# A change to a kernel

A Trainium2 kernel in raw Bass. Each change is traced through the code before it is run; then its result is given, and at the end why.

## The inputs

From the reference program:

~~~python
kernel_name = 'mk_seq_preln_d1_jaxref_r4_2e23f5'
_drawn_inputs = setup_inputs
def setup_inputs(seed: int=0):
    np.random.seed(seed)
    _w = jnp.asarray
    def _L0_attn_setup():
        import jax, jax.numpy as jnp
        import numpy as np
        B, T, D_MODEL, D_STATE = (8, 512, 256, 64)
        key = jax.random.key(seed)
        ks = jax.random.split(key, 10)
        def lecun(k, shape):
            fan_in = shape[0]
            return jax.random.normal(k, shape, dtype=jnp.float32) / jnp.sqrt(jnp.float32(fan_in))
        return {'x': jax.random.normal(ks[0], (B, T, D_MODEL), dtype=jnp.float32), 'W_in': lecun(ks[1], (D_MODEL, D_STATE)), 'b_in': jnp.zeros((D_STATE,), dtype=jnp.float32), 'W_gate': lecun(ks[2], (D_MODEL, D_MODEL)), 'b_gate': jnp.zeros((D_MODEL,), dtype=jnp.float32), 'W_out': lecun(ks[3], (D_MODEL, D_MODEL)), 'b_out': jnp.zeros((D_MODEL,), dtype=jnp.float32), 'A': lecun(ks[4], (D_STATE, D_STATE)) * 0.1, 'Bm': lecun(ks[5], (D_STATE, D_STATE)), 'C': lecun(ks[6], (D_MODEL, D_STATE)), 'D': lecun(ks[7], (D_MODEL, D_STATE))}
    _L0_attn_in = _L0_attn_setup()
    def _L0_ffn_setup():
        import jax, jax.numpy as jnp
        import numpy as np
        B, T, D, E = (4, 256, 256, 8)
        HD = 4 * D
        key = jax.random.key(seed)
        k1, k2, k3, k4 = jax.random.split(key, 4)
        std = 0.5 * D ** (-0.5)
        bound = 3.0 ** 0.5 * std
        x = jax.random.normal(k1, (B, T, D), dtype=jnp.float32)
        router_w = jax.random.normal(k2, (E, D), dtype=jnp.float32) * 0.02
        expert_fc = jax.random.uniform(k3, (E, D, HD), dtype=jnp.float32, minval=-bound, maxval=bound)
        expert_proj = jax.random.normal(k4, (E, D, HD), dtype=jnp.float32) * 0.02
        return {'x': x, 'router_w': router_w, 'expert_fc': expert_fc, 'expert_proj': expert_proj}
    _L0_ffn_in = _L0_ffn_setup()
    _d = {'L0_attn_x': _L0_attn_in['x'], 'L0_attn_W_in': _L0_attn_in['W_in'], 'L0_attn_b_in': _L0_attn_in['b_in'], 'L0_attn_W_gate': _L0_attn_in['W_gate'], 'L0_attn_b_gate': _L0_attn_in['b_gate'], 'L0_attn_W_out': _L0_attn_in['W_out'], 'L0_attn_b_out': _L0_attn_in['b_out'], 'L0_attn_A': _L0_attn_in['A'], 'L0_attn_Bm': _L0_attn_in['Bm'], 'L0_attn_C': _L0_attn_in['C'], 'L0_attn_D': _L0_attn_in['D'], 'L0_ffn_router_w': _L0_ffn_in['router_w'], 'L0_ffn_expert_fc': _L0_ffn_in['expert_fc'], 'L0_ffn_expert_proj': _L0_ffn_in['expert_proj']}
    _x0 = _d['L0_attn_x']
    _d['L0_attn_x'] = jax.random.normal(jax.random.fold_in(jax.random.key(seed), 1), (2, 2048, 256), dtype=_x0.dtype)
    del _x0
    return _d
def setup_inputs(seed=0):
    import zlib
    import numpy as np
    out = dict(_drawn_inputs(seed))
    spreads = {'L0_attn_b_in': (0.0, 0.1), 'L0_attn_b_gate': (0.0, 0.324), 'L0_attn_b_out': (0.0, 0.1)}
    factors = {}
    for name, (base, spread) in spreads.items():
        noise = np.random.default_rng([zlib.crc32(name.encode()), seed]).standard_normal(out[name].shape)
        drawn = base * np.exp(spread * noise) if base else spread * noise
        out[name] = jnp.asarray(drawn.astype(out[name].dtype))
    for name, factor in factors.items():
        out[name] = (out[name] * factor).astype(out[name].dtype)
    return out
~~~

## The kernel

This version passes the check below. Parts that the changes do not touch are left out, as marked.

~~~python
from contextlib import ExitStack
import concourse.bass as bass
from concourse import mybir
ALU = mybir.AluOpType
ACT = mybir.ActivationFunctionType
F32 = mybir.dt.float32
F32R = mybir.dt.float32r
I32 = mybir.dt.int32
# ... lines 9 to 19 stand in the diff
    NJ = P
    L = T // NJ
# ... lines 22 to 28 stand in the diff
    WC = KC * HD + HC * D
    EPS = 1e-5
# ... lines 31 to 34 left out
    with ExitStack() as ctx:
        def sem(name):
            return ctx.enter_context(nc.semaphore(name))
        def allocator(stack):
            def sb(name, shape, dt=F32):
                return stack.enter_context(nc.sbuf_tensor(name, shape, dt))
            return sb
        sb = allocator(ctx)
        rows = sb("rows", [P, NB, L, ROW])
# ... lines 44 to 47 left out
        ident = sb("ident", [P, P])
        ones = sb("ones", [P, P])
        tri = sb("tri", [P, P])
        eps_s = sb("eps_s", [P, 1])
# ... lines 52 to 54 left out
        prob = sb("prob", [P, NR, NE])
        pick = sb("pick", [P, NR, NE])
        onehot = sb("onehot", [P, NR, NE])
        count = [sb(f"count{n}", [P, NR, NE]) for n in range(2)]
# ... lines 59 to 64 stand in the diff
        base = sb("base", [P, NE])
        bounds = sb("bounds", [P, NE + 1], I32)
# ... lines 67 to 74 left out
        fetched = sb("fetched", [P, 2, ROW])
# ... lines 76 to 82 left out
        xe = gate_cols[:, 14 * TT:16 * TT].rearrange("p (h d) -> p h d", h=2)
        slot_v = gate_cols[:, 0:NR * NSLOT].rearrange("p (r s) -> p r s", r=NR)
        mixer = ExitStack()
        sb = allocator(mixer)
        hu = sb("hu", [P, L, BC])
# ... lines 88 to 117 stand in the diff
        var_sum = sb("var_sum", [P, L, NB])
        neg_mean = sb("neg_mean", [P, L, NB])
        var = sb("var", [P, L, NB])
        std = sb("std", [P, L, NB])
        rstd = sb("rstd", [P, L, NB])
# ... lines 123 to 128 left out
        sb = allocator(ctx)
        hid_h = sb("hid_h", [P, HC, TT], F32R)
        hid_l = sb("hid_l", [P, HC, TT], F32R)
        wh1 = sb("wh1", [P, WC], F32R)
        wl1 = sb("wl1", [P, WC], F32R)
# ... lines 134 to 143 stand in the diff
        s_const = sem("s_const")
        s_split = sem("s_split")
        s_pmm = sem("s_pmm")
# ... lines 147 to 152 stand in the diff
        s_xn = sem("s_xn")
        s_xt = sem("s_xt")
# ... lines 155 to 157 left out
        s_us = sem("s_us")
        s_g = sem("s_g")
        s_gs = sem("s_gs")
        s_e = sem("s_e")
# ... lines 162 to 171 left out
        s_x1 = sem("s_x1")
        s_bn = sem("s_bn")
        s_mv = sem("s_mv")
# ... lines 175 to 184 stand in the diff
        s_cnt = sem("s_cnt")
        s_hot = sem("s_hot")
# ... lines 187 to 204 left out
        s_res = sem("s_res")
        s_out = sem("s_out")
# ... lines 207 to 214 stand in the diff
                engine.wait_ge(s, value)
            engine.sem_inc(s_tick, 1)
        @block.sync
# ... lines 218 to 242 stand in the diff
            for q in range(4):
                sp.wait_ge(s_nm, (q + 1) * QI)
                sp.wait_ge(s_rc, (q + 1) * QI)
                sp.dma_start(scratch_rows[:, :, q * QI:(q + 1) * QI, :],
                             rows[:, :, q * QI:(q + 1) * QI, :]).then_inc(s_st, 16)
            with sp.Fori(0, NE - 1) as e:
                sp.wait_ge(s_wsd, e + 1)
# ... lines 250 to 255 left out
        def _(pool):
# ... lines 257 to 262 left out
            pool.wait_ge(s_const, 3)
            pool.tensor_copy(powers[:, L, :], ident[0:S, 0:S]).then_inc(s_const, 1)
            pool.memset(eps_s[:], EPS).then_inc(s_const, 1)
            pool.affine_select(out=tri[:], in_=ones[:], compare_op=ALU.is_gt, fill=0.0, base=0,
                               pattern=[[1, P]], channel_multiplier=-1).then_inc(s_const, 1)
            pool.iota(prefer[:], pattern=[[-1, NE]], base=NE, channel_multiplier=0,
                      allow_small_or_imprecise_dtypes=True).then_inc(s_const, 1)
            pool.iota(lane[:], pattern=[[1, P]], base=0, channel_multiplier=0,
# ... lines 271 to 282 stand in the diff
                    c = slice(n * HALF, (n + 1) * HALF)
                    pool.tensor_scalar(wh[par][:, c], wraw[:, c], 1.0, 0.0, ALU.mult, ALU.add).then_inc(s_wsh, 1)
            def low_weights(par, nth):
                pool.wait_ge(s_wsh, (nth + 1) * 2)
                c = slice(HALF, WC)
                pool.tensor_tensor(wl[par][:, c], wraw[:, c], wh[par][:, c].bitcast(F32),
                                   ALU.subtract).then_inc(s_wsp, 1)
            with pool.Fori(0, L) as i:
                pool.wait_ge(s_xn, i + 1)
                for b in range(NB):
# ... lines 293 to 298 stand in the diff
            pool.wait_ge(s_st, 16 * 4)
            pool.wait_ge(s_out, 32)
            def fetch(t):
                pool.tensor_copy(id_in[:], ids[:, bass.ds(t * 2, 2)]).then_inc(s_idc, 1)
# ... lines 303 to 348 left out
        def _(act):
            def copies(n, pairs):
                act.wait_ge(s_pmm, n)
                for dst, src in pairs:
                    last = act.copy(dst, src)
                last.then_inc(s_pcp, 1)
            for n, m in enumerate((1, 2, 4, 8)):
                new = bank[5][0:S, 0:m * S]
                pairs = [(powers[:, L - 2 * m:L - m, :].rearrange("p k s -> p (k s)"), new),
                         (pow_t[:, n, :], bank[2][0:S, 0:S])]
# ... lines 359 to 377 stand in the diff
                    act.wait_ge(s_g, i - 1)
                act.copy(xt_h[:, par, :, :].rearrange("p k c -> p (k c)"), bank[par][:, :]).then_inc(s_xth, 1)
            def block_a(i, par, free, more=True):
# ... lines 381 to 405 stand in the diff
                    act.copy(hu[0:S, bass.ds(i + 1, 1), 0:NJ].rearrange("p o c -> p (o c)"),
                             bank[2][0:S, 0:NJ]).then_inc(s_hs0, 1)
                if upto == 4 * L or 1 <= upto < L + 1:
                    act.wait_ge(s_mv, i)
                    if upto >= 3:
# ... lines 411 to 430 stand in the diff
                act.copy(xe_h[:].rearrange("p k c -> p (k c)"), bank[4][:, :]).then_inc(s_xeh, 1)
# ... lines 432 to 452 left out
        def _(pe):
            def three_pass(dst, lhs, rhs, start, stop):
                pe.matmul(dst, lhs[1], rhs[0], start=start, stop=False)
                pe.matmul(dst, lhs[0], rhs[1], start=False, stop=False)
                return pe.matmul(dst, lhs[0], rhs[0], start=False, stop=stop)
# ... lines 458 to 465 stand in the diff
                one(bank[5][0:S, 0:m * S], tr, powers[:, L - m:L, :].rearrange("p k s -> p (k s)"))
                one(bank[2][0:S, 0:S], powers[:, L - m, :], tr).then_inc(s_pmm, 1)
# ... lines 468 to 490 stand in the diff
                        last = pe.transpose(bank[par][:, k * BC + b * NJ:k * BC + (b + 1) * NJ],
                                            src[:, par, b, k * P:(k + 1) * P], ident[:])
                last.then_inc(done, 1)
            def turn_a(i, par, free):
                pe.wait_ge(s_xn, i + 1)
                if free:
                    pe.wait_ge(s_xtl, i - 1)
                turn(xn, par, s_xt)
            def block_a(i, par, nth):
                pe.wait_ge(s_xtl, i + 1)
# ... lines 501 to 508 stand in the diff
                for m in range(KC):
                    for k in range(KC):
                        w = (w_gate_h[:, k, m * P:(m + 1) * P], w_gate_l[:, k, m * P:(m + 1) * P])
                        last = three_pass(bank[3 + par][:, m * BC:(m + 1) * BC], w, xs(k), k == 0, k == KC - 1)
# ... lines 513 to 538 stand in the diff
            for r in range(4):
# ... lines 540 to 547 left out
            def block_b(i, par, upto=4 * L):
                live = lambda lo, hi: upto == 4 * L or lo <= upto < hi
# ... lines 550 to 569 left out
                if live(1, L + 1):
                    pe.wait_ge(s_yg, i)
                    if upto >= 2:
# ... lines 573 to 601 stand in the diff
            one(bank[0][:, 0:NE], tri[:], total)
            one(bank[1][:, 0:NE], ones[:], total).then_inc(s_cnt, 1)
            for r in range(NR):
                if r % (NR // 2) == 0:
                    pe.wait_ge(s_hot, 1 + r // (NR // 2))
# ... lines 607 to 619 left out
            with pe.Fori(0, NE // 2) as q:
                for par in range(2):
# ... lines 622 to 625 left out
                    with pe.Fori(first, end) as t:
# ... lines 627 to 651 left out
                            last = project(c)
# ... lines 653 to 682 stand in the diff
                for b in range(NB):
                    last = dve.tensor_scalar(xn[:, par, b, :],
                                             rows[:, b, bass.ds(i, 1), 0:D].rearrange("p o d -> p (o d)"),
                                             neg_mean[:, bass.ds(i, 1), b], rstd[:, bass.ds(i, 1), b],
                                             ALU.add, ALU.mult)
                last.then_inc(s_xn, 1)
            def low1(i, par):
                dve.wait_ge(s_xth, i + 1)
# ... lines 691 to 709 stand in the diff
            dve.tensor_copy(sums_t[:], bank67[:, :, 0:S]).then_inc(s_ecp, 1)
            for b in range(NB):
                dve.wait_ge(s_cmm, b + 1)
                dve.tensor_copy(carry[:, 0, b, :], bank[b][0:S, 0:NJ]).then_inc(s_ccp, 1)
# ... lines 714 to 736 left out
            def block_b(i, par, upto=4 * L):
                live = lambda lo, hi: upto == 4 * L or lo <= upto < hi
                if live(0, L - 1):
                    dve.wait_ge(s_h, i + 1)
                    dve.tensor_copy(hu[0:S, bass.ds(i + 1, 1), NJ:BC].rearrange("p o c -> p (o c)"),
                                    bank67[0:S, 1, 0:NJ]).then_inc(s_hs1, 1)
                if live(0, L):
# ... lines 744 to 746 left out
                    dve.tensor_tensor(yg[:, par, :, :], bank[3 + par][:, :].rearrange("p (m c) -> p m c", m=KC),
                                      gate[:, :, bass.ds(i, 1), :].rearrange("p m o c -> p m (o c)"),
# ... lines 749 to 770 stand in the diff
                                            rows[:, b, bass.ds(i - 1, 1), 0:D].rearrange("p o d -> p (o d)"))
                    last.then_inc(s_bn, 1)
                    wait_apart(dve, (s_bn, i))
                    for b in range(NB):
# ... lines 775 to 787 stand in the diff
                block_b(i, i % 2, i)
            chain = [0]
            def link(ins):
                chain[0] += 1
                ins.then_inc(s_rt, 1)
                dve.wait_ge(s_rt, chain[0])
            def over_e(v):
# ... lines 795 to 803 stand in the diff
            link(dve.tensor_reduce(rsum[:], prob[:], AX_X, ALU.add))
# ... lines 805 to 851 left out
            dve.tensor_scalar(ids[:], bank[2][:, 0:NSLOT], float(NTOK), None, ALU.add).then_inc(s_ids, 1)
            def prepare(t):
                dve.wait_ge(s_in, t * 32 + 32)
# ... lines 855 to 862 stand in the diff
                dve.tensor_tensor(xe_l[:].rearrange("p k c -> p (k c)"), bank[4][:, :],
                                  xe_h[:].rearrange("p k c -> p (k c)").bitcast(F32), ALU.subtract).then_inc(s_xel, 1)
# ... lines 865 to 910 left out
def kernel(**inputs):
# ... lines 912 to 915 left out
    g = {k: _np.asarray(v) for k, v in inputs.items()}
# ... lines 917 to 936 stand in the diff
    nc = _bacc.Bacc("TRN2", target_bir_lowering=False, num_devices=1)
    arrays, args = {}, []
    for name, a in lay.items():
        a = _np.ascontiguousarray(a)
        arrays[f"{name}_dram"] = a
        args.append(nc.dram_tensor(f"{name}_dram", a.shape, _mybir.dt.from_np(a.dtype), kind="ExternalInput").ap())
    nb, t, d = lay["x_in"].shape
    args.append(nc.dram_tensor("out_dram", (nb * t, d), _mybir.dt.float32, kind="ExternalOutput").ap())
# ... lines 945 to 947 left out
~~~

## The check

Each version is built for the chip and then run in the instruction-level simulator with its race detector on. The run must end, and the outputs must be finite and agree with the reference within bounds. A version can fail by a data race, a semaphore race, a deadlock, NaN or inf, wrong values, a read of memory that it has not written, or a refusal by the build. The simulator fills memory that was never written with NaN and refuses most reads of bytes that still belong to an earlier tile.

## Change 1, to the kernel above

~~~diff
--- before.py
+++ after.py
@@ -9,11 +9,10 @@
 U32 = mybir.dt.uint32
 AX_X = mybir.AxisListType.X
 P = 128
-def ssm_moe_kernel(nc, x, w_in, b_in, w_gate, b_gate, w_out, b_out, a_mat, ab_t, b_mat, c_t, d_t,
-                   router_t, fc, proj, out):
+def ssm_moe_kernel(nc, x, w_mix, w_gate, w_out, w_out_t, b_out, bias_cols, a_mat, ab, ab_t, cd_t, fc, proj, out):
     NB, T, D = x.shape
     S = a_mat.shape[0]
-    NE = router_t.shape[1]
+    NE = fc.shape[0]
     HD = fc.shape[3]
     KC = D // P
     HC = HD // P
@@ -22,7 +21,8 @@
     NR = NB * L
     NTOK = NB * T
     BC = NB * NJ
-    ROW = D + 2
+    CM, CS = D + NE, D + NE + 1
+    ROW = D + NE + 2
     TT = 2 * P
     NT = NTOK // TT + NE - 1
     NSLOT = 2 * (NT + 2)
@@ -59,6 +59,7 @@
         rmax = sb("rmax", [P, NR])
         rsum = sb("rsum", [P, NR])
         prefer = sb("prefer", [P, NE])
+        sums_r = sb("sums_r", [P, 2, NE])
         tiles_i = sb("tiles_i", [P, NE], I32)
         tiles = sb("tiles", [P, NE])
         ends = [sb(f"ends{n}", [P, NE]) for n in range(2)]
@@ -88,30 +89,29 @@
         xn = sb("xn", [P, 2, NB, D])
         xt_h = sb("xt_h", [P, 2, KC, BC], F32R)
         xt_l = sb("xt_l", [P, 2, KC, BC], F32R)
-        x2t = sb("x2t", [P, 2, KC, BC])
-        u_rows = sb("u_rows", [S, 2, BC])
+        mix = sb("mix", [P, 2, BC])
         yg = sb("yg", [P, 2, KC, BC])
-        w_in_s = sb("w_in_s", [P, KC, 2 * S])
-        w_in_h = sb("w_in_h", [P, KC, 2 * S], F32R)
-        w_in_l = sb("w_in_l", [P, KC, 2 * S], F32R)
+        w_mix_s = sb("w_mix_s", [P, KC, 2 * S])
+        w_mix_h = sb("w_mix_h", [P, KC, 2 * S], F32R)
+        w_mix_l = sb("w_mix_l", [P, KC, 2 * S], F32R)
         w_gate_s = sb("w_gate_s", [P, KC, D])
         w_gate_h = sb("w_gate_h", [P, KC, D], F32R)
         w_gate_l = sb("w_gate_l", [P, KC, D], F32R)
-        w_out_s = sb("w_out_s", [P, KC, D])
-        router_s = sb("router_s", [P, KC, NE])
-        b_in_s = sb("b_in_s", [P, 1])
-        b_gate_s = sb("b_gate_s", [P, KC])
+        w_ext = sb("w_ext", [P, KC, D + NE])
+        w_out_t_s = sb("w_out_t_s", [P, KC, D])
+        bias_s = sb("bias_s", [P, 1 + 2 * KC])
+        b_out_m = sb("b_out_m", [P, KC, P])
         b_out_s = sb("b_out_s", [P, D])
         ab_t_s = sb("ab_t_s", [S, 2 * S])
-        c_t_s = sb("c_t_s", [S, D])
-        d_t_s = sb("d_t_s", [P, D])
+        cd_t_s = sb("cd_t_s", [P, D])
         ycat = sb("ycat", [P, D])
         step_w = sb("step_w", [P, S])
         powers = sb("powers", [S, L + 1, S])
         pow_t = sb("pow_t", [S, 4, S])
         carry_w = sb("carry_w", [S, 10, S])
         carry_t = sb("carry_t", [S, 5, S])
-        chunk_w = sb("chunk_w", [S, L, S])
+        chunk_w = sb("chunk_w", [P, L, S])
+        router_term = sb("router_term", [P, NR, NE])
         stats = sb("stats", [P, L, NB, 6])
         mean_sum = sb("mean_sum", [P, L, NB])
         mean_dif = sb("mean_dif", [P, L, NB])
@@ -134,10 +134,13 @@
         wh, wl = [wh0, wh1], [wl0, wl1]
         lo_hot = wh1[:, 0:NR * P].rearrange("p (r c) -> p r c", r=NR)
         slot_r = wl1[:, 0:NR * NSLOT].rearrange("p (r s) -> p r s", r=NR)
-        bank = [ctx.enter_context(nc.psum_tensor(f"bank{n}", [P, 512], F32)) for n in range(6)]
+        bank01 = ctx.enter_context(nc.psum_tensor("bank01", [P, 2, 512], F32))
+        bank = [bank01[:, 0, :], bank01[:, 1, :]]
+        bank += [ctx.enter_context(nc.psum_tensor(f"bank{n}", [P, 512], F32)) for n in range(2, 6)]
         bank67 = ctx.enter_context(nc.psum_tensor("bank67", [P, 2, 512], F32))
         s_ab = sem("s_ab")
         s_x = [sem(f"s_xq{n}") for n in range(4)]
+        s_wa = sem("s_wa")
         s_wl = sem("s_wl")
         s_rawf = sem("s_rawf")
         s_rawp = sem("s_rawp")
@@ -147,6 +150,10 @@
         s_pcp = sem("s_pcp")
         s_yc = sem("s_yc")
         s_ycs = sem("s_ycs")
+        s_bm = sem("s_bm")
+        s_hu = sem("s_hu")
+        s_rx = sem("s_rx")
+        s_rp = sem("s_rp")
         s_bn0 = sem("s_bn0")
         s_stat = sem("s_stat")
         s_std = sem("s_std")
@@ -175,10 +182,6 @@
         s_nm = sem("s_nm")
         s_std2 = sem("s_std2")
         s_rc = sem("s_rc")
-        s_xn2 = sem("s_xn2")
-        s_xt2 = sem("s_xt2")
-        s_x2s = sem("s_x2s")
-        s_lg = sem("s_lg")
         s_st = sem("s_st")
         s_rt = sem("s_rt")
         s_exp = sem("s_exp")
@@ -207,8 +210,18 @@
         s_tick = sem("s_tick")
         block = ctx.enter_context(nc.Block())
         QI = L // 4
-        R_COUNT = 15
-        NWL = 16 * 13
+        EXP_COUNT = 5
+        R_COUNT = 18
+        ROUTER = rows[:, :, :, :].rearrange("p b i w -> p i b w")[:, :, :, D:D + NE]
+        NEG_MEAN2 = rows[:, :, :, :].rearrange("p b i w -> p i b w")[:, :, :, CM]
+        RSTD2 = rows[:, :, :, :].rearrange("p b i w -> p i b w")[:, :, :, CS]
+        def by_block(v):
+            return v.rearrange("p (i b) e -> p i b e", b=NB)
+        def all_e(v):
+            return v.unsqueeze(3).to_broadcast([P, L, NB, NE])
+        def all_rows(v):
+            return v.unsqueeze(1).unsqueeze(1).to_broadcast([P, L, NB, NE])
+        NWL = 16 * 5
         HALF = WC // 2
         def wait_apart(engine, *waits):
             for s, value in waits:
@@ -218,25 +231,21 @@
         def _(sp):
             sp.dma_start(ab_t_s[:], ab_t).then_inc(s_ab, 16)
             sp.dma_start(powers[:, L - 1, :], a_mat).then_inc(s_ab, 16)
-            for q in range(4):
+            def load_x(q):
                 for b in range(NB):
                     sp.dma_start(rows[:, b, q * QI:(q + 1) * QI, 0:D],
                                  x_rows[:, b, q * QI:(q + 1) * QI, :]).then_inc(s_x[q], 16)
-            for n in range(2):
-                sp.dma_start(w_in_s[:, :, n * S:(n + 1) * S],
-                             w_in.rearrange("(k p) s -> p k s", p=P)).then_inc(s_wl, 16)
-            sp.dma_start(w_gate_s[:], w_gate.rearrange("(k p) s -> p k s", p=P)).then_inc(s_wl, 16)
-            with nc.allow_non_contiguous_dma(reason="bias vectors"):
-                for n in range(2):
-                    sp.dma_start(b_in_s[n * S:(n + 1) * S, :],
-                                 b_in.rearrange("(p o) -> p o", o=1)).then_inc(s_wl, 16)
-                sp.dma_start(b_gate_s[:], b_gate.rearrange("(k p) -> p k", p=P)).then_inc(s_wl, 16)
-            sp.dma_start(c_t_s[:], c_t).then_inc(s_wl, 16)
-            sp.dma_start(d_t_s[S:2 * S, :], d_t).then_inc(s_wl, 16)
-            sp.dma_start(step_w[0:S, :], a_mat).then_inc(s_wl, 16)
-            sp.dma_start(step_w[S:2 * S, :], b_mat).then_inc(s_wl, 16)
-            sp.dma_start(w_out_s[:], w_out.rearrange("(k p) s -> p k s", p=P)).then_inc(s_wl, 16)
-            sp.dma_start(router_s[:], router_t.rearrange("(k p) s -> p k s", p=P)).then_inc(s_wl, 16)
+            load_x(0)
+            load_x(1)
+            sp.dma_start(w_mix_s[:], w_mix.rearrange("(k p) s -> p k s", p=P)).then_inc(s_wa, 16)
+            sp.dma_start(w_gate_s[:], w_gate.rearrange("(k p) s -> p k s", p=P)).then_inc(s_wa, 16)
+            sp.dma_start(bias_s[:], bias_cols).then_inc(s_wa, 16)
+            load_x(2)
+            load_x(3)
+            sp.dma_start(cd_t_s[:], cd_t).then_inc(s_wl, 16)
+            sp.dma_start(step_w[:], ab).then_inc(s_wl, 16)
+            sp.dma_start(w_ext[:, :, 0:D], w_out.rearrange("(k p) s -> p k s", p=P)).then_inc(s_wl, 16)
+            sp.dma_start(w_out_t_s[:], w_out_t.rearrange("(k p) s -> p k s", p=P)).then_inc(s_wl, 16)
             sp.dma_start(b_out_s[:], b_out.rearrange("(o d) -> o d", o=1).to_broadcast([P, D])).then_inc(s_wl, 16)
             sp.dma_start(wraw[:, 0:KC * HD], fc[0].rearrange("p k h -> p (k h)")).then_inc(s_rawf, 16)
             sp.dma_start(wraw[:, KC * HD:], proj[0].rearrange("p k d -> p (k d)")).then_inc(s_rawp, 16)
@@ -271,12 +280,14 @@
                       allow_small_or_imprecise_dtypes=True).then_inc(s_const, 1)
             pool.iota(token[:], pattern=[[1, L], [T, NB]], base=-NTOK, channel_multiplier=L,
                       allow_small_or_imprecise_dtypes=True).then_inc(s_const, 1)
-            pool.wait_ge(s_wl, NWL)
-            pool.tensor_scalar(w_in_h[:], w_in_s[:], 1.0, 0.0, ALU.mult, ALU.add).then_inc(s_split, 1)
+            pool.memset(chunk_w[0:S, :, :], 0.0).then_inc(s_const, 1)
+            pool.wait_ge(s_wa, 3 * 16)
+            pool.tensor_scalar(w_mix_h[:], w_mix_s[:], 1.0, 0.0, ALU.mult, ALU.add).then_inc(s_split, 1)
             pool.tensor_scalar(w_gate_h[:], w_gate_s[:], 1.0, 0.0, ALU.mult, ALU.add).then_inc(s_split, 1)
             pool.wait_ge(s_split, 2)
-            pool.tensor_tensor(w_in_l[:], w_in_s[:], w_in_h[:].bitcast(F32), ALU.subtract).then_inc(s_split, 1)
+            pool.tensor_tensor(w_mix_l[:], w_mix_s[:], w_mix_h[:].bitcast(F32), ALU.subtract).then_inc(s_split, 1)
             pool.tensor_tensor(w_gate_l[:], w_gate_s[:], w_gate_h[:].bitcast(F32), ALU.subtract).then_inc(s_split, 1)
+            pool.wait_ge(s_wl, NWL)
             def high_weights(par, nth):
                 for n, loaded in enumerate((s_rawf, s_rawp)):
                     wait_apart(pool, (loaded, (nth + 1) * 16))
@@ -293,6 +304,15 @@
                     row = rows[:, b, bass.ds(i, 1), 0:D].rearrange("p o d -> p (o d)")
                     last = pool.tensor_tensor(row, row, b_out_s[:], ALU.add)
                 last.then_inc(s_bias, 1)
+            pool.wait_ge(s_ycs, 1)
+            pool.wait_ge(s_rx, 1)
+            pool.tensor_tensor(by_block(router_term[:]), all_e(neg_mean[:]), all_rows(sums_r[:, 0, :]),
+                               ALU.mult).then_inc(s_rp, 1)
+            pool.tensor_tensor(ROUTER, ROUTER, all_e(std[:]), ALU.mult).then_inc(s_rp, 1)
+            pool.wait_ge(s_rp, 2)
+            pool.tensor_tensor(ROUTER, ROUTER, by_block(router_term[:]), ALU.subtract).then_inc(s_rp, 1)
+            pool.wait_ge(s_rp, 3)
+            pool.tensor_tensor(ROUTER, ROUTER, all_rows(sums_r[:, 1, :]), ALU.add).then_inc(s_rp, 1)
             high_weights(0, 0)
             low_weights(0, 0)
             pool.wait_ge(s_ids, 1)
@@ -359,19 +379,26 @@
                 if m == 8:
                     pairs.append((carry_w[:, 0, :], bank[5][0:S, 0:S]))
                 copies(n + 1, pairs)
-            copies(5, [(chunk_w[:, 0:8, :].rearrange("p k s -> p (k s)"), bank[0][0:S, :]),
-                       (chunk_w[:, 8:16, :].rearrange("p k s -> p (k s)"), bank[1][0:S, :])])
-            for r in range(3):
-                copies(6 + 2 * r, [(carry_w[:, 3 * r + 1, :], bank[5][0:S, 0:S]),
-                                   (carry_t[:, 2 * r, :], bank[2][0:S, 0:S])])
-                pairs = [(carry_w[:, 3 * r + 2:3 * r + 4, :].rearrange("p k s -> p (k s)"), bank[5][0:S, 0:2 * S])]
-                if r < 2:
-                    pairs.append((carry_t[:, 2 * r + 1, :], bank[2][0:S, 0:S]))
-                copies(7 + 2 * r, pairs)
+            def std1(half):
+                h = slice(half * L // 2, (half + 1) * L // 2)
+                act.wait_ge(s_stat, 7 * half + 6)
+                act.activation(std[:, h, :], var[:, h, :], ACT.Sqrt, bias=eps_s[:, 0:1]).then_inc(s_std, 1)
             act.wait_ge(s_const, 5)
-            act.wait_ge(s_stat, 6)
-            act.activation(std[:], var[:], ACT.Sqrt, bias=eps_s[:, 0:1]).then_inc(s_std, 1)
-            act.wait_ge(s_wl, NWL)
+            std1(0)
+            copies(5, [(chunk_w[S:2 * S, n * 8:(n + 1) * 8, :].rearrange("p k s -> p (k s)"),
+                        bank67[S:2 * S, n, :]) for n in range(2)])
+            act.wait_ge(s_wa, 3 * 16)
+            def carry_powers(n):
+                r = n // 2
+                if n % 2 == 0:
+                    copies(6 + n, [(carry_w[:, 3 * r + 1, :], bank[2][0:S, 0:S]),
+                                   (carry_t[:, 2 * r, :], bank[2][0:S, 2 * S:3 * S])])
+                else:
+                    pairs = [(carry_w[:, 3 * r + 2:3 * r + 4, :].rearrange("p k s -> p (k s)"),
+                              bank[2][0:S, 0:2 * S])]
+                    if r < 2:
+                        pairs.append((carry_t[:, 2 * r + 1, :], bank[2][0:S, 2 * S:3 * S]))
+                    copies(6 + n, pairs)
             def high1(i, par, free):
                 act.wait_ge(s_xt, i + 1)
                 if free:
@@ -381,25 +408,34 @@
                 act.wait_ge(s_u, i + 1)
                 if free:
                     act.wait_ge(s_e, i - 1)
-                act.activation(u_rows[:, par, :], bank[2][0:S, 0:BC], ACT.Identity, bias=b_in_s[0:S, 0:1])
-                act.activation(hu[S:2 * S, bass.ds(i, 1), :].rearrange("p o c -> p (o c)"), bank[2][S:2 * S, 0:BC],
-                               ACT.Identity, bias=b_in_s[S:2 * S, 0:1]).then_inc(s_us, 1)
+                    act.wait_ge(s_hu, i - 1)
+                act.activation(mix[:, par, :], bank[2][:, 0:BC], ACT.Identity, bias=bias_s[:, 0:1]).then_inc(s_us, 1)
                 if more:
                     high1(i + 1, 1 - par, free or par == 1)
                 act.wait_ge(s_g, i + 1)
                 for m in range(KC):
                     last = act.activation(gate[:, m, bass.ds(i, 1), :].rearrange("p o c -> p (o c)"),
                                           bank[3 + par][:, m * BC:(m + 1) * BC], ACT.Sigmoid,
-                                          bias=b_gate_s[:, m:m + 1])
+                                          bias=bias_s[:, 1 + m:2 + m])
                 last.then_inc(s_gs, 1)
             high1(0, 0, False)
-            block_a(0, 0, False)
-            block_a(1, 1, False)
-            with act.Fori(1, L // 2 - 1) as q:
+            for i in range(8):
+                block_a(i, i % 2, i >= 2)
+                if i < 6:
+                    carry_powers(i)
+                if i == 5:
+                    std1(1)
+            with act.Fori(4, L // 2 - 1) as q:
                 for par in range(2):
                     block_a(q * 2 + par, par, True)
             block_a(L - 2, 0, True)
             block_a(L - 1, 1, True, more=False)
+            act.wait_ge(s_e, L)
+            act.copy(ROUTER, bank[5][:, 0:NR * NE].rearrange("p (i b e) -> p i b e", b=NB, e=NE)).then_inc(s_rx, 1)
+            act.wait_ge(s_yc, 1)
+            act.copy(w_ext[:, :, D:D + NE], bank[3][:, D:D + KC * NE].rearrange("p (m e) -> p m e", e=NE))
+            act.copy(sums_r[:], bank[3][:, D + KC * NE:D + (KC + 2) * NE].rearrange("p (n e) -> p n e", e=NE))
+            act.copy(ycat[:], bank[3][:, 0:D]).then_inc(s_ycs, 1)
             def block_b(i, par, upto=4 * L):
                 if upto == 4 * L or upto < L - 1:
                     act.wait_ge(s_h, i + 1)
@@ -411,20 +447,14 @@
                         act.wait_ge(s_rc, i - 2)
                     act.activation(std2[:, 1 - par, :], mv2[:, 1 - par, :, 1], ACT.Sqrt,
                                    bias=eps_s[:, 0:1]).then_inc(s_std2, 1)
-                if upto == 4 * L or 3 <= upto < L + 3:
-                    act.wait_ge(s_xt2, i - 2)
-                    if upto >= 5:
-                        act.wait_ge(s_lg, i - 4)
-                    act.copy(x2t[:, 1 - par, :, :].rearrange("p k c -> p (k c)"),
-                             bank[1 - par][:, :]).then_inc(s_x2s, 1)
-            for i in range(6):
+            for i in range(4):
                 block_b(i, i % 2, i)
-            with act.Fori(3, L // 2 - 1) as q:
+            with act.Fori(2, L // 2 - 1) as q:
                 for par in range(2):
                     block_b(q * 2 + par, par)
-            for i in range(L - 2, L + 3):
+            for i in range(L - 2, L + 1):
                 block_b(i, i % 2, i)
-            act.wait_ge(s_rt, 2)
+            act.wait_ge(s_rt, EXP_COUNT)
             act.activation(prob[:], prob[:], ACT.Exp).then_inc(s_exp, 1)
             def high_x(t):
                 act.wait_ge(s_xet, t + 1)
@@ -458,8 +488,7 @@
             def one(dst, lhs, rhs):
                 return pe.matmul(dst, lhs, rhs, start=True, stop=True)
             pe.wait_ge(s_ab, 32)
-            at, bt = ab_t_s[:, 0:S], ab_t_s[:, S:2 * S]
-            tr = at
+            tr = ab_t_s[:, 0:S]
             for n, m in enumerate((1, 2, 4, 8)):
                 if n:
                     pe.wait_ge(s_pcp, n)
@@ -468,23 +497,25 @@
                 tr = pow_t[:, n, :]
             pe.wait_ge(s_pcp, 4)
             pe.wait_ge(s_const, 4)
-            one(bank[0][0:S, :], bt, powers[:, 1:9, :].rearrange("p k s -> p (k s)"))
-            one(bank[1][0:S, :], bt, powers[:, 9:17, :].rearrange("p k s -> p (k s)")).then_inc(s_pmm, 1)
-            for r in range(3):
-                b1, b2 = carry_w[:, 3 * r, :], carry_w[:, 3 * r + 1, :]
+            for n in range(2):
+                last = one(bank67[:, n, :], ab_t_s[:],
+                           powers[:, 1 + 8 * n:9 + 8 * n, :].rearrange("p k s -> p (k s)"))
+            last.then_inc(s_pmm, 1)
+            def carry_powers(n):
+                r = n // 2
+                tr = pow_t[:, 3, :] if r == 0 else carry_t[:, 2 * r - 1, :]
                 t2 = carry_t[:, 2 * r, :]
-                if r:
-                    pe.wait_ge(s_pcp, 5 + 2 * r)
-                one(bank[5][0:S, 0:S], tr, b1)
-                one(bank[2][0:S, 0:S], b1, tr).then_inc(s_pmm, 1)
-                pe.wait_ge(s_pcp, 6 + 2 * r)
-                last = one(bank[5][0:S, 0:2 * S], t2, carry_w[:, 3 * r:3 * r + 2, :].rearrange("p k s -> p (k s)"))
-                if r < 2:
-                    last = one(bank[2][0:S, 0:S], b2, t2)
-                    tr = carry_t[:, 2 * r + 1, :]
+                if n:
+                    pe.wait_ge(s_pcp, 5 + n)
+                if n % 2 == 0:
+                    one(bank[2][0:S, 0:S], tr, carry_w[:, 3 * r, :])
+                    last = one(bank[2][0:S, 2 * S:3 * S], carry_w[:, 3 * r, :], tr)
+                else:
+                    last = one(bank[2][0:S, 0:2 * S], t2,
+                               carry_w[:, 3 * r:3 * r + 2, :].rearrange("p k s -> p (k s)"))
+                    if r < 2:
+                        last = one(bank[2][0:S, 2 * S:3 * S], carry_w[:, 3 * r + 1, :], t2)
                 last.then_inc(s_pmm, 1)
-            pe.wait_ge(s_wl, NWL)
-            one(bank[3][:, 0:D], ab_t_s[:], c_t_s[:]).then_inc(s_yc, 1)
             def turn(src, par, done):
                 for k in range(KC):
                     for b in range(NB):
@@ -501,8 +532,10 @@
                 xs = lambda k: (xt_h[:, par, k, :], xt_l[:, par, k, :])
                 if nth:
                     pe.wait_ge(s_us, i)
+                if 1 <= nth <= 6:
+                    pe.wait_ge(s_pcp, 5 + nth)
                 for k in range(KC):
-                    last = three_pass(bank[2][:, 0:BC], (w_in_h[:, k, :], w_in_l[:, k, :]), xs(k), k == 0, k == KC - 1)
+                    last = three_pass(bank[2][:, 0:BC], (w_mix_h[:, k, :], w_mix_l[:, k, :]), xs(k), k == 0, k == KC - 1)
                 last.then_inc(s_u, 1)
                 if nth >= 2:
                     pe.wait_ge(s_gs, i - 1)
@@ -513,26 +546,45 @@
                 last.then_inc(s_g, 1)
                 pe.wait_ge(s_us, i + 1)
                 for b in range(NB):
-                    last = pe.matmul(bank67[:, b, 0:S], u_rows[:, par, b * NJ:(b + 1) * NJ],
+                    one(bank[5][:, bass.ds(i * (NB * NE) + b * NE, NE)],
+                        mix[0:NE, par, b * NJ:(b + 1) * NJ], ident[0:NE, 0:NE])
+                for b in range(NB):
+                    last = pe.matmul(bank67[:, b, 0:S], mix[:, par, b * NJ:(b + 1) * NJ],
                                      chunk_w[:, bass.ds(i, 1), :].rearrange("p o s -> p (o s)"),
                                      start=(nth == 0), stop=(nth == L - 1))
                 last.then_inc(s_e, 1)
             pe.wait_ge(s_split, 4)
-            pe.wait_ge(s_pcp, 11)
             turn_a(0, 0, False)
             turn_a(1, 1, False)
-            pe.wait_ge(s_ycs, 2)
-            block_a(0, 0, 0)
-            turn_a(2, 0, True)
-            block_a(1, 1, 1)
-            with pe.Fori(1, L // 2 - 1) as q:
+            pe.wait_ge(s_pcp, 5)
+            pe.wait_ge(s_const, 10)
+            for i in range(8):
+                if i:
+                    turn_a(i + 1, (i + 1) % 2, True)
+                block_a(i, i % 2, i)
+                if i < 6:
+                    carry_powers(i)
+            with pe.Fori(4, L // 2 - 1) as q:
                 for par in range(2):
                     i = q * 2 + par
                     turn_a(i + 1, 1 - par, True)
-                    block_a(i, par, 2)
+                    block_a(i, par, 7)
             turn_a(L - 1, 1, True)
             block_a(L - 2, 0, L - 2)
             block_a(L - 1, 1, L - 1)
+            pe.wait_ge(s_wl, NWL)
+            pe.wait_ge(s_gs, L)
+            pe.wait_ge(s_bm, 1)
+            router = [w_mix_s[:, k, 0:NE] for k in range(KC)]
+            pe.matmul(bank[3][:, 0:D], ab_t_s[:], cd_t_s[0:S, :], start=True, stop=False)
+            pe.matmul(bank[3][:, 0:D], ident[S:2 * S, :], cd_t_s[S:2 * S, :], start=False, stop=True)
+            stationary = [[w_out_t_s[:, k, m * P:(m + 1) * P] for k in range(KC)] for m in range(KC)]
+            stationary += [[ones[:]] * KC, [b_out_m[:, k, :] for k in range(KC)]]
+            for n, lhs in enumerate(stationary):
+                for k in range(KC):
+                    last = pe.matmul(bank[3][:, D + n * NE:D + (n + 1) * NE], lhs[k], router[k],
+                                     start=(k == 0), stop=(k == KC - 1))
+            last.then_inc(s_yc, 1)
             pe.wait_ge(s_ecp, 1)
             for b in range(NB):
                 pe.transpose(bank[b][0:S, 0:NJ], sums_t[:, b, :], ident[:]).then_inc(s_cmm, 1)
@@ -573,29 +625,16 @@
                         pe.wait_ge(s_x1, i - 1)
                     for b in range(NB):
                         for m in range(KC):
-                            last = pe.matmul(bank[5][:, b * D:(b + 1) * D], yg[:, 1 - par, m, b * NJ:(b + 1) * NJ],
-                                             w_out_s[:, m, :], start=(m == 0), stop=(m == KC - 1))
+                            last = pe.matmul(bank01[:, b, 0:D + NE], yg[:, 1 - par, m, b * NJ:(b + 1) * NJ],
+                                             w_ext[:, m, :], start=(m == 0), stop=(m == KC - 1))
                     last.then_inc(s_o, 1)
-                if live(3, L + 3):
-                    pe.wait_ge(s_xn2, i - 2)
-                    if upto >= 5:
-                        pe.wait_ge(s_x2s, i - 4)
-                    turn(xn, 1 - par, s_xt2)
-                if live(4, L + 4):
-                    pe.wait_ge(s_x2s, i - 3)
-                    for b in range(NB):
-                        for k in range(KC):
-                            last = pe.matmul(bank67[:, 0, bass.ds(i * (NB * NE) + (b * NE - 4 * NB * NE), NE)],
-                                             x2t[:, par, k, b * NJ:(b + 1) * NJ], router_s[:, k, :],
-                                             start=(k == 0), stop=(k == KC - 1))
-                    last.then_inc(s_lg, 1)
-            pe.wait_ge(s_ycs, 2)
-            for i in range(6):
+            pe.wait_ge(s_ycs, 1)
+            for i in range(4):
                 block_b(i, i % 2, i)
-            with pe.Fori(3, L // 2 - 1) as q:
+            with pe.Fori(2, L // 2 - 1) as q:
                 for par in range(2):
                     block_b(q * 2 + par, par)
-            for i in range(L - 2, L + 4):
+            for i in range(L - 2, L + 1):
                 block_b(i, i % 2, i)
             pe.wait_ge(s_rt, R_COUNT)
             total = count[1][:, NR - 1, :]
@@ -653,30 +692,37 @@
                         last.then_inc(s_pj, 1)
         @block.vector
         def _(dve):
-            for q in range(4):
+            def statistics(i):
+                for b in range(NB):
+                    last = dve.bn_stats(stats[:, bass.ds(i, 1), b, :].rearrange("p o s -> p (o s)"),
+                                        rows[:, b, bass.ds(i, 1), 0:D].rearrange("p o d -> p (o d)"))
+                last.then_inc(s_bn0, 1)
+            def variance(half):
+                h = slice(half * L // 2, (half + 1) * L // 2)
+                st, done = stats[:, h, :, :], 7 * half
+                dve.wait_ge(s_bn0, (half + 1) * L // 2)
+                dve.tensor_tensor(mean_sum[:, h, :], st[:, :, :, 1], st[:, :, :, 4], ALU.add).then_inc(s_stat, 1)
+                dve.tensor_tensor(mean_dif[:, h, :], st[:, :, :, 1], st[:, :, :, 4], ALU.subtract).then_inc(s_stat, 1)
+                dve.tensor_tensor(var_sum[:, h, :], st[:, :, :, 2], st[:, :, :, 5], ALU.add).then_inc(s_stat, 1)
+                dve.wait_ge(s_stat, done + 3)
+                dve.tensor_scalar(neg_mean[:, h, :], mean_sum[:, h, :], -0.5, None, ALU.mult).then_inc(s_stat, 1)
+                dve.scalar_tensor_tensor(out=mean_dif[:, h, :], in0=mean_dif[:, h, :], scalar=0.25,
+                                         in1=mean_dif[:, h, :], op0=ALU.mult, op1=ALU.mult).then_inc(s_stat, 1)
+                dve.wait_ge(s_stat, done + 5)
+                dve.scalar_tensor_tensor(out=var[:, h, :], in0=var_sum[:, h, :], scalar=1.0 / D,
+                                         in1=mean_dif[:, h, :], op0=ALU.mult, op1=ALU.add).then_inc(s_stat, 1)
+            def inverse(half):
+                h = slice(half * L // 2, (half + 1) * L // 2)
+                dve.wait_ge(s_std, half + 1)
+                dve.reciprocal(rstd[:, h, :], std[:, h, :]).then_inc(s_stat, 1)
+                dve.wait_ge(s_stat, 7 * half + 7)
+            for q in range(2):
                 dve.wait_ge(s_x[q], 16 * NB)
-                with dve.Fori(q * QI, (q + 1) * QI) as i:
-                    for b in range(NB):
-                        last = dve.bn_stats(stats[:, bass.ds(i, 1), b, :].rearrange("p o s -> p (o s)"),
-                                            rows[:, b, bass.ds(i, 1), 0:D].rearrange("p o d -> p (o d)"))
-                    last.then_inc(s_bn0, 1)
-            dve.wait_ge(s_bn0, L)
-            dve.tensor_tensor(mean_sum[:], stats[:, :, :, 1], stats[:, :, :, 4], ALU.add).then_inc(s_stat, 1)
-            dve.tensor_tensor(mean_dif[:], stats[:, :, :, 1], stats[:, :, :, 4], ALU.subtract).then_inc(s_stat, 1)
-            dve.tensor_tensor(var_sum[:], stats[:, :, :, 2], stats[:, :, :, 5], ALU.add).then_inc(s_stat, 1)
-            dve.wait_ge(s_stat, 3)
-            dve.tensor_scalar(neg_mean[:], mean_sum[:], -0.5, None, ALU.mult).then_inc(s_stat, 1)
-            dve.scalar_tensor_tensor(out=mean_dif[:], in0=mean_dif[:], scalar=0.25, in1=mean_dif[:],
-                                     op0=ALU.mult, op1=ALU.mult).then_inc(s_stat, 1)
-            dve.wait_ge(s_stat, 5)
-            dve.scalar_tensor_tensor(out=var[:], in0=var_sum[:], scalar=1.0 / D, in1=mean_dif[:],
-                                     op0=ALU.mult, op1=ALU.add).then_inc(s_stat, 1)
-            dve.wait_ge(s_std, 1)
-            dve.reciprocal(rstd[:], std[:]).then_inc(s_stat, 1)
-            dve.wait_ge(s_yc, 1)
-            dve.tensor_copy(ycat[0:S, :], bank[3][0:S, 0:D]).then_inc(s_ycs, 1)
-            dve.tensor_tensor(ycat[S:2 * S, :], bank[3][S:2 * S, 0:D], d_t_s[S:2 * S, :], ALU.add).then_inc(s_ycs, 1)
-            dve.wait_ge(s_stat, 7)
+                with dve.Fori(q * QI // 2, (q + 1) * QI // 2) as n:
+                    statistics(n * 2)
+                    statistics(n * 2 + 1)
+            variance(0)
+            inverse(0)
             def norm1(i, par, free):
                 if free:
                     dve.wait_ge(s_xt, i - 1)
@@ -691,19 +737,41 @@
                 dve.tensor_tensor(xt_l[:, par, :, :].rearrange("p k c -> p (k c)"), bank[par][:, :],
                                   xt_h[:, par, :, :].rearrange("p k c -> p (k c)").bitcast(F32),
                                   ALU.subtract).then_inc(s_xtl, 1)
+            def place_u(i, par):
+                dve.wait_ge(s_us, i + 1)
+                dve.tensor_copy(hu[S:2 * S, bass.ds(i, 1), :].rearrange("p o c -> p (o c)"),
+                                mix[S:2 * S, par, :]).then_inc(s_hu, 1)
             norm1(0, 0, False)
             norm1(1, 1, False)
             low1(0, 0)
-            norm1(2, 0, True)
-            low1(1, 1)
-            with dve.Fori(1, L // 2 - 1) as q:
+            for i in range(1, 8):
+                norm1(i + 1, (i + 1) % 2, True)
+                low1(i, i % 2)
+                place_u(i - 1, (i - 1) % 2)
+                if i <= 4:
+                    if i % 2:
+                        dve.wait_ge(s_x[2 + i // 2], 16 * NB)
+                    statistics(L // 2 + 2 * i - 2)
+                    statistics(L // 2 + 2 * i - 1)
+                elif i == 5:
+                    variance(1)
+                elif i == 6:
+                    inverse(1)
+            with dve.Fori(4, L // 2 - 1) as q:
                 for par in range(2):
                     i = q * 2 + par
                     norm1(i + 1, 1 - par, True)
                     low1(i, par)
+                    place_u(i - 1, 1 - par)
             norm1(L - 1, 1, True)
             low1(L - 2, 0)
+            place_u(L - 3, 1)
             low1(L - 1, 1)
+            place_u(L - 2, 0)
+            for k in range(KC):
+                last = dve.tensor_scalar(b_out_m[:, k, :], ones[:], bias_s[:, 1 + KC + k:2 + KC + k], None, ALU.mult)
+            last.then_inc(s_bm, 1)
+            place_u(L - 1, 1)
             dve.memset(hu[0:S, 0, 0:1], 0.0)
             dve.memset(hu[0:S, 0, NJ:NJ + 1], 0.0)
             dve.wait_ge(s_e, L)
@@ -749,22 +817,15 @@
                                       ALU.mult).then_inc(s_yg, 1)
                 if live(2, L + 2):
                     dve.wait_ge(s_std2, i - 1)
-                    dve.reciprocal(rows[:, :, bass.ds(i - 2, 1), D + 1].rearrange("p b o -> p (b o)"),
+                    dve.reciprocal(rows[:, :, bass.ds(i - 2, 1), CS].rearrange("p b o -> p (b o)"),
                                    std2[:, par, :]).then_inc(s_rc, 1)
-                    dve.wait_ge(s_rc, i - 1)
-                    if upto >= 4:
-                        dve.wait_ge(s_xt2, i - 3)
-                    for b in range(NB):
-                        row = rows[:, b, bass.ds(i - 2, 1), :].rearrange("p o w -> p (o w)")
-                        last = dve.tensor_scalar(xn[:, par, b, :], row[:, 0:D], row[:, D:D + 1],
-                                                 row[:, D + 1:D + 2], ALU.add, ALU.mult)
-                    last.then_inc(s_xn2, 1)
                 if live(1, L + 1):
                     dve.wait_ge(s_o, i)
                     dve.wait_ge(s_bias, i)
-                    x1 = rows[:, :, bass.ds(i - 1, 1), 0:D].rearrange("p b o d -> p b (o d)")
-                    dve.tensor_tensor(x1, bank[5][:, :].rearrange("p (b d) -> p b d", b=NB), x1,
-                                      ALU.add).then_inc(s_x1, 1)
+                    if upto == 1:
+                        dve.wait_ge(s_rp, 4)
+                    x1 = rows[:, :, bass.ds(i - 1, 1), 0:CM].rearrange("p b o d -> p b (o d)")
+                    dve.tensor_tensor(x1, bank01[:, :, 0:CM], x1, ALU.add).then_inc(s_x1, 1)
                     wait_apart(dve, (s_x1, i))
                     for b in range(NB):
                         last = dve.bn_stats(stats2[:, 1 - par, b, :],
@@ -775,13 +836,13 @@
                         last = dve.bn_aggr(mv2[:, 1 - par, b, :], stats2[:, 1 - par, b, :])
                     last.then_inc(s_mv, 1)
                     dve.wait_ge(s_mv, i)
-                    dve.tensor_scalar(rows[:, :, bass.ds(i - 1, 1), D].rearrange("p b o -> p (b o)"),
+                    dve.tensor_scalar(rows[:, :, bass.ds(i - 1, 1), CM].rearrange("p b o -> p (b o)"),
                                       mv2[:, 1 - par, :, 0], -1.0, None, ALU.mult).then_inc(s_nm, 1)
-            for i in range(6):
+            for i in range(4):
                 block_b(i, i % 2, i)
                 if i == 0:
                     low_weights(0, 0)
-            with dve.Fori(3, L // 2 - 1) as q:
+            with dve.Fori(2, L // 2 - 1) as q:
                 for par in range(2):
                     block_b(q * 2 + par, par)
             for i in range(L - 2, L + 2):
@@ -795,9 +856,14 @@
                 return v.unsqueeze(2).to_broadcast([P, NR, NE])
             def over_r(v):
                 return v.unsqueeze(1).to_broadcast([P, NR, NE])
-            dve.wait_ge(s_lg, L)
+            dve.wait_ge(s_nm, L)
+            dve.wait_ge(s_rc, L)
+            dve.wait_ge(s_x1, L)
             dve.wait_ge(s_const, 9)
-            logits = bank67[:, 0, 0:NR * NE].rearrange("p (r e) -> p r e", e=NE)
+            logits = pick[:]
+            link(dve.tensor_tensor(by_block(onehot[:]), all_e(NEG_MEAN2), all_rows(sums_r[:, 0, :]), ALU.mult))
+            link(dve.tensor_tensor(by_block(prob[:]), ROUTER, by_block(onehot[:]), ALU.add))
+            link(dve.tensor_tensor(by_block(logits), by_block(prob[:]), all_e(RSTD2), ALU.mult))
             link(dve.tensor_reduce(rmax[:], logits, AX_X, ALU.max))
             link(dve.tensor_tensor(prob[:], logits, over_e(rmax[:]), ALU.subtract))
             dve.wait_ge(s_exp, 1)
@@ -855,8 +921,8 @@
                 dve.tensor_copy(kept[:, bass.ds(t % 2, 1), :, :].rearrange("p o h d -> p (o h) d"),
                                 fetched[:, :, 0:D])
                 for h in range(2):
-                    last = dve.tensor_scalar(xe[:, h, :], fetched[:, h, 0:D], fetched[:, h, D:D + 1],
-                                             fetched[:, h, D + 1:D + 2], ALU.add, ALU.mult)
+                    last = dve.tensor_scalar(xe[:, h, :], fetched[:, h, 0:D], fetched[:, h, CM:CM + 1],
+                                             fetched[:, h, CS:CS + 1], ALU.add, ALU.mult)
                 last.then_inc(s_xe, 1)
             def low_x(t):
                 dve.wait_ge(s_xeh, t + 1)
@@ -917,20 +983,23 @@
     fc = g["L0_ffn_expert_fc"]
     pj = g["L0_ffn_expert_proj"]
     ne, d, hd = fc.shape
+    w_in, router = g["L0_attn_W_in"], g["L0_ffn_router_w"]
+    state = w_in.shape[1]
+    gap = _np.zeros((d, state - ne), w_in.dtype)
+    b_in, b_gate, b_out = (g["L0_attn_" + n] for n in ("b_in", "b_gate", "b_out"))
     lay = {
         "x_in": g["L0_attn_x"],
-        "w_in": g["L0_attn_W_in"],
-        "b_in": g["L0_attn_b_in"],
+        "w_mix": _np.concatenate([router.T, gap, w_in], axis=1),
         "w_gate": g["L0_attn_W_gate"],
-        "b_gate": g["L0_attn_b_gate"],
         "w_out": g["L0_attn_W_out"],
-        "b_out": g["L0_attn_b_out"],
+        "w_out_t": g["L0_attn_W_out"].T,
+        "b_out": b_out,
+        "bias_cols": _np.concatenate([_np.concatenate([_np.zeros_like(b_in), b_in])[:, None],
+                                      b_gate.reshape(-1, P).T, b_out.reshape(-1, P).T], axis=1),
         "a_mat": g["L0_attn_A"],
+        "ab": _np.concatenate([g["L0_attn_A"], g["L0_attn_Bm"]], axis=0),
         "ab_t": _np.concatenate([g["L0_attn_A"].T, g["L0_attn_Bm"].T], axis=1),
-        "b_mat": g["L0_attn_Bm"],
-        "c_t": g["L0_attn_C"].T,
-        "d_t": g["L0_attn_D"].T,
-        "router_t": g["L0_ffn_router_w"].T,
+        "cd_t": _np.concatenate([g["L0_attn_C"].T, g["L0_attn_D"].T], axis=0),
         "fc": fc.reshape(ne, d // P, P, hd).transpose(0, 2, 1, 3),
         "proj": pj.transpose(0, 2, 1).reshape(ne, hd // P, P, d).transpose(0, 2, 1, 3),
     }
~~~

### Trace

1. The hunks in order.
   - Signature: `w_mix`, `w_out_t`, `bias_cols`, `ab`, `cd_t` arrive; `NE = fc.shape[0]`.
   - `CM, CS = 264, 265`, `ROW = 266`.
   - Buffers: `sums_r`, `mix`, `w_ext`, `w_out_t_s`, `b_out_m`, `router_term` added; `chunk_w` has 128 partitions; `x2t` and `u_rows` go.
   - PSUM: banks 0 and 1 become `bank01`.
   - Semaphores: `s_wa`, `s_bm`, `s_hu`, `s_rx`, `s_rp` in; `s_xn2`, `s_xt2`, `s_x2s`, `s_lg` out. `EXP_COUNT` 5, `R_COUNT` 18, `NWL` 80.
   - SP: x quarters interleaved with weights.
   - Pool: a memset, split waits, router arithmetic.
   - ACT: `std1` halves, `carry_powers`, one `mix` activation, final copies.
   - PE: chunk powers in bank67, carry powers in bank 2, router product in bank 5, `s_yc` group in bank 3, `block_b` output in `bank01`.
   - DVE: halved statistics, `place_u`, `b_out_m`, x1 over 264 columns, three new `link` ops, fetched columns.
   - Host: new layouts.

2. Host layout. The `lay` order x_in, w_mix, w_gate, w_out, w_out_t, b_out, bias_cols, a_mat, ab, ab_t, cd_t, fc, proj equals the signature. `w_mix` is 8+56+64 = 128 columns. `bias_cols` is 1+2+2 = 5 columns, equal to `1 + 2 * KC`. `cd_t` and `ab` have 128 rows. Closed.

3. DMA counts. `s_wa` gets three DMAs and is waited at 48. `s_wl` gets cd_t, step_w, w_ext, w_out_t, b_out: 80 = `NWL`. Both are waited only at the full total. `bias_s` on DVE has no direct wait, but ACT waited `s_wa` before raising `s_us`, and DVE waits on `s_us`.

4. `s_const`. Pool reaches 3, then powers 4, eps 5, tri 6, prefer 7, lane 8, token 9, and the new memset 10. PE waits 10 before `block_a(0)`, so `chunk_w[0:S]` is zero. ACT fills `chunk_w[S:2 * S]` under `s_pcp` 5. The `mix` rows 0 to 63 are finite (8 router rows, 56 zero columns, zero bias), so the full-height product adds zero to the old sum.

5. Statistics halves. Half 0: `s_stat` 1–3, wait 3, 4–5, wait 5, 6; ACT waits 6; reciprocal gives 7. Half 1: 8–10, wait 10, 11–12, wait 12, 13; ACT waits 13; reciprocal gives 14, waited. `s_bn0` is waited at 8, then 16. DVE trips 1 to 4 cover rows 8 to 15, with `s_x[2]` at trip 1 and `s_x[3]` at trip 3. `norm1(8)` comes at trip 7, after `inverse(1)` at trip 6.

6. Can `inverse(1)` deadlock? It needs ACT `std1(1)`, behind `carry_powers(5)`, which needs PE `carry_powers(5)`, behind PE `block_a(5)`, which needs `low1(5)` (DVE trip 5). ACT also needs `variance(1)`, reached at trip 5 after `place_u(4)`, which needs `s_us` 5. DVE trip 6 first needs `high1(6)` and `s_us` 6, both inside ACT `block_a(5)`. No cycle.

7. Carry powers in bank 2. Counts: chunk copy makes `s_pcp` 5; step n makes 6+n. PE step n waits 5+n; `block_a(nth)` for nth 1 to 6 waits 5+nth, exactly the copy of step nth-1. Step n follows `pe.wait_ge(s_us, i + 1)`, so ACT has read the mix product. Last: n=5 writes `carry_w[:, 8:10]` of 10, with `carry_t[:, 4]` of 5 as stationary operand. Columns 0:2S and 2S:3S do not accumulate, so repeated starts are harmless.

8. `mix` and `hu`. ACT at i waits `s_e` i-1 and `s_hu` i-1, the readers of the same parity at i-2. DVE calls `place_u` for 0–6 unrolled, 7–12 in the loop (i 8–13), then 13, 14, 15: sixteen. For i=8 ACT needs `place_u(6)`, at DVE trip 7 behind `low1(7)`, whose `high1(7)` is in ACT `block_a(6)`. No cycle. PE reads `hu` after `s_ecp`, raised by DVE after `place_u(15)`; VectorE is a strict FIFO, and that later op waits on `s_e` L besides.

9. Bank 5 router product. Columns `i*16 + b*8`, last 248:256. Each is a single matmul with `start=True`; nothing accumulates there. ACT copies after `s_e` 16, which the later matmul of the last trip raises; the PSUM page says MATMULs complete in program order. Carry lines between `s_ecp` and `block_b` are partly left out; whether one writes bank 5 or 3 early is not shown.

10. Bank 3 group. PE waits `s_gs` 16, `s_wl` 80 and `s_bm` 1. The groups occupy 0:256, then 256:288, each complete before the next start. By the Trainium skill's PSUM page a start clears bits over the bank, not data, so finished columns survive. Algebra: `w_out_t_s` blocks give W_out·router, `ones` gives the column sums, `b_out_m` gives b_out·router; `ident[S:2 * S, :]` puts D onto rows 64 to 127. Is the pair K rows 0–63 then 64–127 into one bank a hazard? The skill's TensorE and PSUM pages warn that different row tiles may overlap and collide in one bank. Nothing printed orders these two except the PE queue. On silicon this is an exposure; whether the simulator's detector compares two accesses of one engine is not shown. It stays as residual risk.

11. Pool arithmetic. Since x = xn·std − neg_mean, router·x is `ROUTER*std - neg_mean*sum`, then the bias sum is added: the four ops do that. Waits `s_rp` 2 and 3 order the chain. `sums_r` and `w_ext` precede the ycat copy that raises `s_ycs`. DVE `block_b(1)` waits `s_rp` 4; Pool needs nothing from DVE `block_b`, so `low_weights` at i=0 also ends. Each operand has three free dims and sits in SBUF: legal for GpSimd.

12. `block_b`. PE writes `bank01[:, b, 0:264]`, one bank per b, after `s_x1` i-1, so the previous reader is done. It first writes after `s_yg` 1, and DVE reads of banks 0/1 for `carry` precede that in DVE's stream. DVE adds 264 columns, CM excluded. Trips: PE and ACT 0–3, 4–13, 14–16; DVE to 17. `s_o`, `s_x1`, `s_mv`, `s_nm`, `s_rc` each reach 16. The stores wait on `s_nm` and `s_rc`, after x1, so all 266 columns are written.

13. Routing. Links: onehot 1, prob 2, logits 3, rmax 4, prob 5; ACT waits `EXP_COUNT` 5. Three added gives 18. Row order i·NB+b matches the former logits columns. `logits` is now `pick[:]`; a hidden read of `logits` after `pick` is rewritten is not visible. `sums_r` lives in `ctx`, outside the mixer storage, so it is still valid here.

14. Space. `ctx` grows by about 1.1 KiB while the mixer shrinks slightly; the total cannot be formed.

15. Weighing. No printed step yields a certain fault. The riskiest new access is `hu`/`mix` moving to DVE, closed by `act.wait_ge(s_hu, i - 1)`; next is `ROUTER`, closed by `dve.wait_ge(s_rp, 4)`. What remains is the row-tile pair in bank 3 and hidden carry-phase bank use. The forecast is a pass.

Verdict before the run: it passes the check (chance of passing: 76 in 100).

### Result

The version failed with a data race.

~~~text
PsumBankConflict: PSUM bank conflict (core 0): PE WRITE(bank3) and the earlier PE WRITE(bank3) both use PSUM bank 3, partitions 0-31, and nothing orders them: the earlier instruction is PE instruction #438 and engine PE is only synchronized with PE instructions through #433. PSUM collision: two Tensor Engine matmuls from different row tiles (stationary operands at SBUF partitions 0 and 64, tiling mode 64x128) write the same PSUM bank quadrant (partitions 0-127 and 0-127) without ordering. The PE array runs different row tiles of one tiling mode concurrently; on trn2 this is NRT error 1004 (PSUM_COLLISION) at 4 or more fp32 columns per matmul and silently wrong sums at 1-2 columns.
Prior Instruction I-1521 :  PE Matmult wait:S[s_bm]>=1 out=[dt.float32@bank3_set:[[512, 128], [1, 256]]] in=[dt.float32@cd_t_s_set:[[256, 64], [1, 256]], dt.float32@ab_t_s_set:[[128, 64], [1, 128]]] start_tensor_calc=True stop_tensor_calc=False tile_size=(64, 128) tile_position=(0, 0) 
Current Instruction I-1522 :  PE Matmult out=[dt.float32@bank3_set:[[512, 128], [1, 256]]] in=[dt.float32@cd_t_s_set+16384:[[256, 64], [1, 256]], dt.float32@ident_set+8192:[[128, 64], [1, 128]]] start_tensor_calc=False stop_tensor_calc=True tile_size=(64, 128) tile_position=(64, 0) 
~~~

## Trying a fix

Step 10 found this. I-1521 (`ab_t_s`, tile position (0, 0)) and I-1522 (`ident[S:2 * S, :]`, position (64, 0)) both write bank 3 in 64x128 mode. A repair must make the second wait for the first's completion; an increment on that matmul supplies it.

~~~diff
--- before.py
+++ after.py
@@ -433,5 +433,5 @@
             act.wait_ge(s_e, L)
             act.copy(ROUTER, bank[5][:, 0:NR * NE].rearrange("p (i b e) -> p i b e", b=NB, e=NE)).then_inc(s_rx, 1)
-            act.wait_ge(s_yc, 1)
+            act.wait_ge(s_yc, 2)
             act.copy(w_ext[:, :, D:D + NE], bank[3][:, D:D + KC * NE].rearrange("p (m e) -> p m e", e=NE))
             act.copy(sums_r[:], bank[3][:, D + KC * NE:D + (KC + 2) * NE].rearrange("p (n e) -> p n e", e=NE))
@@ -577,5 +577,6 @@
             pe.wait_ge(s_bm, 1)
             router = [w_mix_s[:, k, 0:NE] for k in range(KC)]
-            pe.matmul(bank[3][:, 0:D], ab_t_s[:], cd_t_s[0:S, :], start=True, stop=False)
+            pe.matmul(bank[3][:, 0:D], ab_t_s[:], cd_t_s[0:S, :], start=True, stop=False).then_inc(s_yc, 1)
+            pe.wait_ge(s_yc, 1)
             pe.matmul(bank[3][:, 0:D], ident[S:2 * S, :], cd_t_s[S:2 * S, :], start=False, stop=True)
             stationary = [[w_out_t_s[:, k, m * P:(m + 1) * P] for k in range(KC)] for m in range(KC)]
~~~

PE waits for `s_yc` 1 from the first matmul before the second row tile starts. The final group raises it to 2, after that wait, and ACT now waits for 2, so it cannot read bank 3 early. No cycle forms: the first matmul needs nothing behind the wait. The later groups use 128-row stationaries, a different mode. The remaining risk is a second fault in the left-out carry lines, where bank 5 or 3 may be reused before ACT has copied it. Chance of passing: 77 in 100.

The patched version passed the check.

The run confirms that a completion wait between the two row tiles is enough for the check; the patched version was not run on a chip. The patch cures the fault and keeps the whole change. The wait is one repair, not the only one as "must" suggested: leaving the addition of D to DVE, as before the change, would remove the pair too. The raised wait in ACT belongs to the reused `s_yc`, and no run tested it alone.

## Why change 1 failed

The deciding rule is on the Trainium skill's PSUM page: different row tiles may not access one bank at the same time, and software must order them. Before the change one matmul, `one(bank[3][:, 0:D], ab_t_s[:], c_t_s[:])`, wrote these columns from one row tile, and DVE added `d_t_s` on its way to `ycat`. The change moved that addition into PSUM.

A chip would be harmed too: that page measured error 1004 for such pairs at 4 or more fp32 columns.

The trace in hindsight. Step 10 reached the place but did not decide it. It wrote "Nothing printed orders these two except the PE queue" and still called the pair "residual risk", on the ground that the detector might not compare two accesses of one engine. That doubt was no reason to leave the pair undecided: the PSUM page asks software to synchronise different row tiles. The slices `cd_t_s[0:S, :]` and `cd_t_s[S:2 * S, :]` with S = 64, the shared output `bank[3][:, 0:D]` and the missing wait settled it in print.

Step 9 used "MATMULs complete in program order" for bank 5, which is sound there, since ACT waits for `s_e`, which a later matmul raises. That sentence does not excuse different row tiles writing one bank. Step 15 is false where it says "No printed step yields a certain fault" and where it ranks `hu`/`mix` as the riskiest access: the bank 3 pair was a fault in the printed code, and the forecast of a pass fell with it.

The other risk that steps 9 and 15 kept open, the use of banks 5 and 3 in the left-out carry lines, brought no fault in the patched version's run.

To carry over. When matmuls write the same quadrant of one PSUM bank, accumulating or not, and their operands start at different SBUF partitions and span fewer than 128 rows, work out each row tile. Between differing row tiles of one tiling mode require a wait for the earlier one's completion or an explicit drain, or give them separate banks, since the PE queue order is not enough.
